# A change to a kernel

A Trainium2 kernel in raw Bass. Each change is traced through the code before it is run; then its result is given, and at the end why.

## The inputs

From the reference program:

~~~python
kernel_name = 'mk_adaln_attn_ffn_d1_seqx_r8_47e517'
~~~

The reference program's inputs, by name, type and shape:

~~~text
x: float32 [4, 256, 256]
fside_BxSxS_0: float32 [4, 256, 256]
cond_512: float32 [4, 64]
L0_cond_w: float32 [256]
L0_cond_u: float32 [256]
L0_attn_W_K: float32 [16, 128, 256]
L0_attn_W_Q: float32 [16, 128, 256]
L0_attn_W_V: float32 [16, 128, 256]
L0_attn_W_O: float32 [256, 2048]
L0_cond2_w: float32 [256]
L0_cond2_u: float32 [256]
L0_ffn_gate_w: float32 [8, 256]
L0_ffn_expert_w: float32 [8, 256, 256]
L0_ffn_expert_b: float32 [8, 256]
~~~

## The kernel

This version passes the check below. Parts that the changes do not touch are left out, as marked.

~~~python
import concourse.bass as bass
import concourse.mybir as mybir
from concourse.alu_op_type import AluOpType as ALU
ACT = mybir.ActivationFunctionType
AX = mybir.AxisListType
F32, F32R, U32 = mybir.dt.float32, mybir.dt.float32r, mybir.dt.uint32
P = 128
B, T, C = 4, 256, 256
TD = 64
H, DH = 16, 128
E = 8
CB = C // P
N = B * T
GROUPS, GH = 4, 4
TT = T // P
SLOT_Q, SLOT_K, SLOT_V, SLOT_O = range(4)
EXPERT_SLOTS = (SLOT_V, SLOT_Q, SLOT_K, SLOT_O)
SCALE = float(DH) ** -0.5
MASKED = -1e10
HUGE = 3.0e38
LIMIT = 30.0
EXP_LIMIT = 10686474581524.463
BLOCKS = [(g, b) for b in range(B) for g in (0, 1)] + [(g, b) for g in (2, 3) for b in range(B)]
UNITS = GH * len(BLOCKS)
LAST_BLOCK = [max(i for i, (g, _) in enumerate(BLOCKS) if g == group) for group in range(GROUPS)]
CONDS = [(b, w) for w in (0, 1) for b in range(B)]
COND_START = (None, None, 5, 13, 21, 29, 37, 45)
COND_DVE, COND_ACT, COND_POOL = (13, 13), (9, 7), (5, 5)
DVE_PLACES = {"min": (-3, "E"), "xd": (0, "M"), "xn": (1, "M"), "gd": (2, "M"), "gn": (3, "M"), "den": (4, "M"),
              "r0": (5, "M"), "r1": (6, "M"), "y": (7, "M")}
ACT_PLACES = {"exps": (-2, "E"), "sxd": (0, "E"), "sxn": (1, "E"), "e1": (2, "E"), "yhi": (7, "E")}
POOL_PLACES = {"ekv": 0, "clamp": 2, "den": 3, "eukv": 4, "num": 5, "y_low": 8}
DVE_FIRST = {"xd": (0, "M"), "xn": (0, "E"), "gd": (1, "M"), "gn": (1, "E"), "den": (2, "M"), "r0": (2, "E"), "r1": (3, "M"), "y": (4, "M")}
ACT_FIRST = {"sxd": (0, "E"), "sxn": (1, "M"), "e1": (1, "E"), "yhi": (4, "E")}
POOL_FIRST = {"ekv": 0, "clamp": 1, "den": 2, "eukv": 3, "num": 4, "y_low": 5}
REFILL = {1: (("qk", 0, 0), ("qk", 1, 1), ("v", 0, 1), ("qk", 2, 2), ("v", 1, 2), ("qk", 3, 3), ("o", 0, 5), ("o", 1, 8)),
# ... lines 37 to 39 left out
SHARES_ACT = (2, 3)
GATE_STEPS = 14
WARM = 5
def cond_base(n, per_kind):
    return sum(per_kind[CONDS[m][1]] for m in range(2 - n % 2, n, 2))
def build(nc, ctx, ap):
    def sb(name, shape, dt):
        return ctx.enter_context(nc.sbuf_tensor(name, shape, dt))
    def sem(name):
        return ctx.enter_context(nc.semaphore(name))
# ... lines 50 to 53 left out
    ones = sb("ones", [TD, P], F32)
    gate_w = sb("gate_w", [P, CB, E], F32)
    expert_b = sb("expert_b", [E, C], F32)
    identf = sb("identf", [P, P], F32)
    negmask = sb("negmask", [P, 2, P], F32)
    iota = sb("iota", [P, E], F32)
    tf = sb("tf", [P, B], F32)
    tdec = sb("tdec", [P, B], F32)
    tout = sb("tout", [P, B], F32)
    thalf = sb("thalf", [P, B], F32)
    ew = sb("ew", [P, 2, CB], F32)
    decay = sb("decay", [P, 2, CB, B], F32)
    rest = sb("rest", [P, 2, CB, B], F32)
    tiles = sb("tiles", [P, 2, 7, CB, T], F32)
    num2 = sb("num2", [P, B, CB, T], F32)
    y2 = sb("y2", [P, B, CB, T], F32)
    y_hi = sb("y_hi", [P, B, CB, T], F32R)
    y_lo = sb("y_lo", [P, B, CB, T], F32R)
    raw = sb("raw", [P, 4, CB, GH * DH], F32)
    w_hi = sb("w_hi", [P, 2, 4, CB, GH * DH], F32R)
    w_lo = sb("w_lo", [P, 2, 4, CB, GH * DH], F32R)
    qk = sb("qk", [P, 2, 2, 2 * T], F32R)
    qk_hi, qk_lo = qk[:, :, 0], qk[:, :, 1]
    v_hi = sb("v_hi", [P, 2, TT, GH * DH], F32R)
    v_lo = sb("v_lo", [P, 2, TT, GH * DH], F32R)
    first_mask = sb("first_mask", [P, 2, P], F32)
    ntop = sb("ntop", [P, 2, 2], F32)
    ssum = sb("ssum", [P, 2, 2], F32)
    rsum = sb("rsum", [P, 2, 2], F32)
    prob = sb("prob", [P, 2, 3 * P], F32)
    pT = sb("pT", [P, 2, 2, 4 * P], F32R)
    z_hi = sb("z_hi", [P, 2, GH, T], F32R)
    z_lo = sb("z_lo", [P, 2, GH, T], F32R)
    logit = sb("logit", [P, TT, E], F32)
    best = sb("best", [P, TT, E], F32)
    besti = sb("besti", [P, TT, E], U32)
    bestf = sb("bestf", [P, TT, E], F32)
    gap = sb("gap", [P, TT], F32)
    gexp = sb("gexp", [P, TT], F32)
    gden = sb("gden", [P, TT], F32)
    gw1 = sb("gw1", [P, TT], F32)
# ... lines 95 to 98 left out
    def ps(name):
        return ctx.enter_context(nc.psum_tensor(name, [P, 512], F32))
# ... lines 101 to 103 left out
    psT = ps("psT")
    psZ = ps("psZ")
    psO = ps("psO")
    psE = [psQK[1], psS[0], psS[1], psQK[0]]
    psB = [psQK[0], psT, psZ, psO]
    psG = psV
    psL = [psV, psQK[0], psV, psV]
    ts = psO[:, 0:B]
    in_temb, in_wu, in_late = sem("in_temb"), sem("in_wu"), sem("in_late")
    in_f0, in_f1, in_f23, in_x0, in_x1, in_x23 = (sem(f"in_{n}") for n in ("f0", "f1", "f23", "x0", "x1", "x23"))
    raw_v, raw_qk, raw_o = sem("raw_v"), sem("raw_qk"), sem("raw_o")
    consts, const_step, ones_set, tsummed = sem("consts"), sem("const_step"), sem("ones_set"), sem("tsummed")
    pre_dve, pre_act = sem("pre_dve"), sem("pre_act")
    f_dve, f_act = sem("f_dve"), sem("f_act")
    c_dve, c_act, c_pool = ([sem(f"c_{n}{k}") for k in range(2)] for n in ("dve", "act", "pool"))
    yhi_done, ylo_done = sem("yhi_done"), sem("ylo_done")
    whi_v, whi_qk, whi_o = sem("whi_v"), sem("whi_qk"), sem("whi_o")
    wlo_v, wlo_qk, wlo_o = sem("wlo_v"), sem("wlo_qk"), sem("wlo_o")
    qk_done, qk_hi_done, qk_ready = sem("qk_done"), sem("qk_hi_done"), sem("qk_ready")
    v_done, v_hi_done, v_ready = sem("v_done"), sem("v_hi_done"), sem("v_ready")
    scored, masked, maxed, exped, recipd, shared = (sem(n) for n in ("scored", "masked", "maxed", "exped", "recipd", "shared"))
    turned, pT_hi_done, pT_ready = sem("turned"), sem("pT_hi_done"), sem("pT_ready")
    pv_done, z_hi_done, z_ready = sem("pv_done"), sem("z_hi_done"), sem("z_ready")
    o_done, x_added = sem("o_done"), sem("x_added")
    tanh_done, y2_done, y2hi_done, y2lo_done = (sem(n) for n in ("tanh_done", "y2_done", "y2hi_done", "y2lo_done"))
    logits_done, gate_step, gate_soft, gates_done = (sem(n) for n in ("logits_done", "gate_step", "gate_soft", "gates_done"))
    gT_done, gT_copied, based, base_added = (sem(n) for n in ("gT_done", "gT_copied", "based", "base_added"))
    expert_done, expert_half, expert_read, stored = (sem(n) for n in ("expert_done", "expert_half", "expert_read", "stored"))
    block = ctx.enter_context(nc.Block())
    EK, EUK, EKV, XD, XN, GD, GN = range(7)
    gatesT = tiles[0:E, 0, XD:XN + 1].rearrange("e i c n -> e (i c) n")
    def cols(t, b):
        return t[:, b]
    def halves(bank):
        return bank[:].rearrange("p (c n) -> p c n", c=2)
    f_ek, f_ekv, f_euk, f_eukv = (halves(bank) for bank in (psQK[0], psQK[1], psS[0], psT))
    f_xd, f_xn = [psV[:, 0:T], psS[1][:, 0:T]], [psZ[:, 0:T], psO[:, 0:T]]
    t0 = tiles[:, 0]
    f_e1 = t0[:, XD]
    def w_view(t, kind, part):
        if kind == "qk":
            return t[:, SLOT_Q:SLOT_K + 1, :, part * DH:(part + 1) * DH]
        return t[:, SLOT_V if kind == "v" else SLOT_O, part]
    PARTS = {"qk": GH, "v": 2, "o": 2}
    def landed_f(b):
        return (in_f0, in_f1, in_f23, in_f23)[b]
    def landed_x(b):
        return (in_x0, in_x1, in_x23, in_x23)[b]
    @block.sync
    def _(sp):
        def load_qk(g):
            if g:
                sp.wait_ge(wlo_qk, g * GH)
            sp.dma_start(raw[:, SLOT_Q:SLOT_K + 1], ap["weights"][g, :, SLOT_Q:SLOT_K + 1]).then_inc(raw_qk, 16)
        def load_v(g):
            if g:
                sp.wait_ge(wlo_v, g * 2)
            sp.dma_start(raw[:, SLOT_V], ap["weights"][g, :, SLOT_V]).then_inc(raw_v, 16)
        def load_o(g):
            if g:
                sp.wait_ge(wlo_o, g * 2)
            sp.dma_start(raw[:, SLOT_O], ap["weights"][g, :, SLOT_O]).then_inc(raw_o, 16)
        def load_f(lo, hi, landed):
            sp.dma_start(fT[:, lo:hi], ap["fT"][:, lo:hi]).then_inc(landed, 16)
        def load_x(lo, hi, landed):
            sp.dma_start(xT[:, lo:hi], ap["xT"][:, lo:hi]).then_inc(landed, 16)
# ... lines 170 to 178 left out
        load_x(2, 4, in_x23)
        sp.dma_start(gate_w[:], ap["gate_w"]).then_inc(in_late, 16)
        sp.dma_start(expert_b[:], ap["expert_b"]).then_inc(in_late, 16)
        for g in range(1, GROUPS + 1):
# ... lines 183 to 191 left out
    def _(pool):
        pool.memset(ones[:], 1.0).then_inc(ones_set, 1)
        pool.memset(identf[:], 0.0).then_inc(const_step, 1)
        pool.memset(negmask[:], 0.0).then_inc(const_step, 1)
        pool.wait_ge(const_step, 2)
        pool.affine_select(out=identf[:], in_=identf[:], compare_op=ALU.not_equal, fill=1.0, base=0,
                           pattern=[[-1, P]], channel_multiplier=1).then_inc(consts, 1)
        pool.affine_select(out=negmask[:, 1], in_=negmask[:, 1], compare_op=ALU.is_ge, fill=MASKED, base=0,
                           pattern=[[-1, P]], channel_multiplier=1).then_inc(consts, 1)
        pool.memset(pT[:, :, :, 0:P].bitcast(F32), 0.0).then_inc(consts, 1)
        for e in range(E):
            pool.memset(iota[:, e:e + 1], float(e)).then_inc(consts, 1)
        def refill(kind, g, part):
            hi, lo = {"v": (whi_v, wlo_v), "qk": (whi_qk, wlo_qk), "o": (whi_o, wlo_o)}[kind]
            pool.wait_ge(hi, g * PARTS[kind] + part + 1)
            pool.tensor_tensor(w_view(w_lo[:, g % 2], kind, part), w_view(raw, kind, part),
                               w_view(w_hi[:, g % 2], kind, part).bitcast(F32), ALU.subtract).then_inc(lo, 1)
        def products(n):
            b, w = CONDS[n]
            k, d0, a0, p0 = n % 2, cond_base(n, COND_DVE), cond_base(n, COND_ACT), cond_base(n, COND_POOL)
            t, f = tiles[:, n % 2], cols(fT, b)
            def ekv():
                pool.wait_ge(c_act[k], a0 + 1)
                pool.tensor_tensor(t[:, EKV], t[:, EK], f, ALU.mult).then_inc(c_pool[k], 1)
            def clamp():
                pool.wait_ge(c_act[k], a0 + 3)
                pool.tensor_scalar(t[:, EUK], t[:, EUK], EXP_LIMIT, None, ALU.min).then_inc(c_pool[k], 1)
            def den():
                pool.wait_ge(c_dve[k], d0 + 7)
                pool.wait_ge(c_pool[k], p0 + 2)
                pool.tensor_tensor(t[:, XD], t[:, EUK], t[:, GD], ALU.add).then_inc(c_pool[k], 1)
            def eukv():
                pool.wait_ge(c_dve[k], d0 + 5)
                pool.tensor_tensor(t[:, EKV], t[:, EUK], f, ALU.mult).then_inc(c_pool[k], 1)
            def num():
                pool.wait_ge(c_dve[k], d0 + 9)
                pool.wait_ge(c_pool[k], p0 + 4)
                pool.tensor_tensor(t[:, XN], t[:, GN], t[:, EKV], ALU.add).then_inc(c_pool[k], 1)
            return {"ekv": ekv, "clamp": clamp, "den": den, "eukv": eukv, "num": num, "y_low": lambda: y_low(n)}
        def shares(u):
            k = u % 2
            pool.wait_ge(recipd, u + 1)
            pool.tensor_scalar(prob[:, k, 0:P], prob[:, k, 0:P], rsum[:, k, 0:1], None, ALU.mult)
            pool.tensor_scalar(prob[:, k, P:3 * P], prob[:, k, P:3 * P], rsum[:, k, 1:2], None, ALU.mult).then_inc(shared, 1)
        def y_low(n):
            b, k = CONDS[n][0], n % 2
            pool.wait_ge(yhi_done, b)
            pool.tensor_tensor(cols(y_lo, b), tiles[:, k, XN], cols(y_hi, b).bitcast(F32), ALU.subtract).then_inc(ylo_done, 1)
        def y2_low(b):
            pool.wait_ge(y2hi_done, b + 1)
            pool.tensor_tensor(cols(y_lo, b), cols(y2, b), cols(y_hi, b).bitcast(F32), ALU.subtract).then_inc(y2lo_done, 1)
        work = {}
        def at(u, f, *args):
            work.setdefault(u, []).append((f, args))
        for n in range(1, len(CONDS)):
            pieces = products(n)
            for name, u in (POOL_FIRST if n == 1 else POOL_PLACES).items():
                if name != "y_low" or CONDS[n][1] == 0:
                    at(u if n == 1 else COND_START[n] + u, pieces[name])
        for g, places in REFILL.items():
            for kind, part, u in places:
                at(u + 1, refill, kind, g, part)
        at(58, y2_low, 0)
        at(62, y2_low, 1)
        for h in range(GH):
            refill("qk", 0, h)
        for kind in ("v", "o"):
            for part in range(2):
                refill(kind, 0, part)
        for u in range(UNITS):
            for f, args in work.get(u, ()):
                f(*args)
            if u not in SHARES_ACT:
                shares(u)
        y2_low(2)
        y2_low(3)
    @block.scalar
    def _(act):
        def refill(kind, g, part):
            landed, hi = {"v": (raw_v, whi_v), "qk": (raw_qk, whi_qk), "o": (raw_o, whi_o)}[kind]
            act.wait_ge(landed, g * 16 + 16)
            if g > 1:
                freed, per_block = {"v": (v_done, TT), "qk": (qk_done, GH), "o": (o_done, CB)}[kind]
                act.wait_ge(freed, per_block * (LAST_BLOCK[g - 2] + 1))
            act.activation(w_view(w_hi[:, g % 2], kind, part), w_view(raw, kind, part), ACT.Copy).then_inc(hi, 1)
        def scaled(x, w, c, b):
            return act.activation(x[:, 0:T - 1], x[:, 0:T - 1], ACT.Copy, scale=rest[:, w, c, b:b + 1])
        act.dma_start(temb[:], ap["temb"]).then_inc(in_temb, 16)
        act.dma_start(wu[:], ap["wu"]).then_inc(in_wu, 16)
# ... lines 281 to 286 left out
        act.wait_ge(f_dve, 1)
        act.activation(f_ek, t0[:, EK], ACT.Exp).then_inc(f_act, 1)
        for c in range(CB):
            act.activation(f_euk[:, c], fT[:, 0, c], ACT.Exp, bias=wu[:, 1, c:c + 1]).then_inc(f_act, 1)
# ... lines 291 to 297 left out
        act.wait_ge(in_x0, 16)
        act.activation(f_e1, cols(xT, 0), ACT.Exp, scale=-1.0).then_inc(f_act, 1)
        act.wait_ge(f_act, 8)
        act.activation(f_e1, f_e1, ACT.Copy, bias=1.0).then_inc(f_act, 1)
        for h in range(GH):
            refill("qk", 0, h)
        for part in range(2):
            refill("v", 0, part)
        def cond(n):
            b, w = CONDS[n]
            k, d0, a0, p0 = n % 2, cond_base(n, COND_DVE), cond_base(n, COND_ACT), cond_base(n, COND_POOL)
            t = tiles[:, k]
            def exps():
                act.wait_ge(c_dve[k], d0 + 1)
                act.activation(t[:, EK], t[:, EK], ACT.Exp).then_inc(c_act[k], 1)
                for c in range(CB):
                    act.activation(t[:, EUK, c], fT[:, b, c], ACT.Exp,
                                   bias=wu[:, 2 * w + 1, c:c + 1]).then_inc(c_act[k], 1)
            def sxd():
                for c in range(CB):
                    act.wait_ge(c_dve[k], d0 + 2 + c)
                    scaled(t[:, XD, c], w, c, b).then_inc(c_act[k], 1)
            def sxn():
                for c in range(CB):
                    act.wait_ge(c_dve[k], d0 + 4 + c)
                    scaled(t[:, XN, c], w, c, b).then_inc(c_act[k], 1)
            def e1():
                act.wait_ge(landed_x(b), 16)
                act.wait_ge(c_dve[k], d0 + 3)
                act.wait_ge(c_pool[k], p0 + 1)
                act.activation(t[:, EK], cols(xT, b), ACT.Exp, scale=-1.0).then_inc(c_act[k], 1)
                act.wait_ge(c_act[k], a0 + 8)
                act.activation(t[:, EK], t[:, EK], ACT.Copy, bias=1.0).then_inc(c_act[k], 1)
            def yhi():
                act.wait_ge(c_dve[k], d0 + 13)
                act.activation(cols(y_hi, b), t[:, XN], ACT.Copy).then_inc(yhi_done, 1)
            return {"exps": exps, "sxd": sxd, "sxn": sxn, "e1": e1, "yhi": yhi}
        def tanh(b):
            act.wait_ge(x_added, 13 + b)
            if b < 2:
                act.wait_ge(c_dve[b], cond_base(6 + b, COND_DVE) + COND_DVE[1])
            else:
                act.wait_ge(y2_done, b - 1)
            act.activation(tiles[:, b % 2, EK], cols(xT, b), ACT.Tanh, scale=0.5).then_inc(tanh_done, 1)
        def y2_high(b):
            act.wait_ge(y2_done, b + 1)
            act.activation(cols(y_hi, b), cols(y2, b), ACT.Copy).then_inc(y2hi_done, 1)
        def base_copy(b):
            act.wait_ge(based, b + 1)
            if b == 0:
                act.wait_ge(c_dve[1], cond_base(7, COND_DVE) + COND_DVE[1])
            act.activation(acc[:, b], psB[b][:].rearrange("p (t n) -> p t n", t=TT),
                           ACT.Copy).then_inc(base_added, 1)
        def gate_exp(b):
            act.wait_ge(gate_step, b * GATE_STEPS + 4)
            act.activation(gexp[:], gap[:], ACT.Exp).then_inc(gate_soft, 1)
        def gates_copy(b):
            act.wait_ge(gT_done, b + 1)
            act.activation(gatesT[:, b], psG[0:E, T // 2:T // 2 + T], ACT.Copy).then_inc(gT_copied, 1)
        def qk_high(u):
            act.wait_ge(qk_done, u + 1)
            if u > 1:
                act.wait_ge(scored, u - 1)
            act.activation(qk_hi[:, u % 2], psQK[u % 2][:], ACT.Copy).then_inc(qk_hi_done, 1)
        def v_high(i, t):
            act.wait_ge(v_done, TT * i + t + 1)
            if i > 1:
                act.wait_ge(pv_done, GH * (i - 1))
            act.activation(v_hi[:, i % 2, t], psV[:], ACT.Copy).then_inc(v_hi_done, 1)
        def exps(u):
            k = u % 2
            for n, (q, lo, hi) in enumerate(((1, P, 3 * P), (0, 0, P))):
                act.wait_ge(maxed, 2 * u + n + 1)
                ins = act.activation(prob[:, k, lo:hi], prob[:, k, lo:hi], ACT.Exp, scale=-1.0,
                                     bias=ntop[:, k, q:q + 1], accum_out=ssum[:, k, q:q + 1])
            ins.then_inc(exped, 1)
        def shares(u):
            k = u % 2
            act.wait_ge(recipd, u + 1)
            act.activation(prob[:, k, 0:P], prob[:, k, 0:P], ACT.Copy, scale=rsum[:, k, 0:1])
            act.activation(prob[:, k, P:3 * P], prob[:, k, P:3 * P], ACT.Copy, scale=rsum[:, k, 1:2]).then_inc(shared, 1)
        def pT_high(u):
            act.wait_ge(turned, u + 1)
            if u > 1:
                act.wait_ge(pv_done, u - 1)
            act.activation(pT[:, u % 2, 0, P:4 * P], psT[:, 0:3 * P], ACT.Copy).then_inc(pT_hi_done, 1)
        def z_high(u):
            i, h = u // GH, u % GH
            act.wait_ge(pv_done, u + 1)
            if i > 1:
                act.wait_ge(o_done, CB * (i - 1))
            act.activation(z_hi[:, i % 2, h], psZ[:, 0:T], ACT.Copy).then_inc(z_hi_done, 1)
        work = {}
        def at(u, place, f, *args):
            work.setdefault((u, place), []).append((f, args))
        for n in range(1, len(CONDS)):
            pieces = cond(n)
            for name, (u, place) in (ACT_FIRST if n == 1 else ACT_PLACES).items():
                if name not in ("e1", "yhi") or CONDS[n][1] == 0:
                    at(u if n == 1 else COND_START[n] + u, place, pieces[name])
        for g, places in REFILL.items():
            for kind, part, u in places:
# ... lines 400 to 409 left out
        def do(u, place):
            for f, args in work.get((u, place), ()):
                f(*args)
        for c in range(CB):
            act.wait_ge(f_dve, 18 + 4 * c)
            act.activation(y_hi[:, 0, c], f_xn[c], ACT.Copy).then_inc(f_act, 1)
        for part in range(2):
            refill("o", 0, part)
# ... lines 418 to 450 left out
    def _(dve):
        dve.wait_ge(in_f0, 16)
        dve.tensor_scalar(t0[:, EK], cols(fT, 0), LIMIT, None, ALU.min).then_inc(f_dve, 1)
        dve.wait_ge(pre_act, 3)
        dve.tensor_scalar(tf[:], tf[:], 1.0, None, ALU.add).then_inc(pre_dve, 1)
        dve.wait_ge(pre_dve, 1)
        dve.reciprocal(tf[:], tf[:]).then_inc(pre_dve, 1)
        dve.wait_ge(pre_dve, 2)
        dve.tensor_scalar(tdec[:], tf[:], 0.5, 0.5, ALU.mult, ALU.add).then_inc(pre_dve, 1)
        dve.wait_ge(pre_dve, 3)
        for c in range(CB):
            dve.tensor_scalar(decay[:, 0, c], tdec[:], ew[:, 0, c:c + 1], None, ALU.mult).then_inc(pre_dve, 1)
        def dec(w, c, b):
            return decay[:, w, c, b:b + 1].to_broadcast([P, T])
        def forward(out, x, w, c, b):
            return dve.tensor_tensor_scan(out, dec(w, c, b), x, 0.0, ALU.mult, ALU.add)
        def backward(out, x, w, c, b):
            return dve.tensor_tensor_scan(out[:, ::-1], dec(w, c, b), x[:, ::-1], 0.0, ALU.mult, ALU.add)
        dve.wait_ge(pre_dve, 5)
        dve.wait_ge(f_act, 1)
        for c in range(CB):
            forward(f_xd[c], f_ek[:, c], 0, c, 0).then_inc(f_dve, 1)
        dve.tensor_tensor(f_ekv, f_ek, cols(fT, 0), ALU.mult).then_inc(f_dve, 1)
        for c in range(CB):
            dve.tensor_scalar(decay[:, 1, c], tdec[:], ew[:, 1, c:c + 1], None, ALU.mult).then_inc(pre_dve, 1)
        dve.wait_ge(pre_dve, 7)
        dve.tensor_scalar(rest[:], decay[:], -1.0, 1.0, ALU.mult, ALU.add).then_inc(pre_dve, 1)
        dve.wait_ge(pre_dve, 8)
        dve.scalar_tensor_tensor(rest[:], decay[:], 1.0, rest[:], ALU.add, ALU.mult).then_inc(pre_dve, 1)
        dve.wait_ge(f_dve, 4)
        for c in range(CB):
            forward(f_xn[c], f_ekv[:, c], 0, c, 0).then_inc(f_dve, 1)
        for c in range(CB):
            dve.wait_ge(f_act, 4 + c)
            backward(t0[:, GD, c], f_xd[c], 0, c, 0).then_inc(f_dve, 1)
        dve.wait_ge(f_act, 3)
        dve.scalar_tensor_tensor(f_eukv, f_euk, EXP_LIMIT, cols(fT, 0), ALU.min, ALU.mult).then_inc(f_dve, 1)
        for c in range(CB):
            dve.wait_ge(f_act, 6 + c)
            backward(t0[:, GN, c], f_xn[c], 0, c, 0).then_inc(f_dve, 1)
        dve.tensor_scalar(tout[:], tf[:], 0.2, 0.8, ALU.mult, ALU.add).then_inc(pre_dve, 1)
        for c in range(CB):
            dve.wait_ge(f_dve, 7 + c)
            dve.scalar_tensor_tensor(f_xd[c], f_euk[:, c], EXP_LIMIT, t0[:, GD, c], ALU.min, ALU.add).then_inc(f_dve, 1)
        dve.wait_ge(pre_dve, 10)
        dve.tensor_scalar(thalf[:], tout[:], 0.5, None, ALU.mult).then_inc(pre_dve, 1)
        dve.wait_ge(f_act, 9)
        for c in range(CB):
            dve.wait_ge(f_dve, 12 + c)
            dve.scalar_tensor_tensor(f_xd[c], f_xd[c], 1e-8, f_e1[:, c], ALU.max, ALU.mult).then_inc(f_dve, 1)
        def first_y(c):
            dve.tensor_tensor(f_xn[c], f_eukv[:, c], t0[:, GN, c], ALU.add).then_inc(f_dve, 1)
            dve.wait_ge(f_dve, 17 + 4 * c)
            dve.scalar_tensor_tensor(f_xn[c], f_xn[c], tout[:, 0:1], t0[:, GD, c], ALU.mult, ALU.mult).then_inc(f_dve, 1)
        def first_y_low(c):
            dve.wait_ge(f_act, 10 + c)
            dve.tensor_tensor(y_lo[:, 0, c], f_xn[c], y_hi[:, 0, c].bitcast(F32), ALU.subtract).then_inc(f_dve, 1)
        def cond(n):
            b, w = CONDS[n]
            k, d0, a0, p0 = n % 2, cond_base(n, COND_DVE), cond_base(n, COND_ACT), cond_base(n, COND_POOL)
            t, f = tiles[:, k], cols(fT, b)
            def clamp():
                dve.wait_ge(landed_f(b), 16)
                if n == 2:
                    dve.wait_ge(f_dve, 23)
                if n > 2:
                    dve.wait_ge(c_dve[k], d0)
                    dve.wait_ge(c_act[k], a0)
                    dve.wait_ge(c_pool[k], p0)
                    if CONDS[n - 2][1] == 0:
                        dve.wait_ge(yhi_done, CONDS[n - 2][0])
                        dve.wait_ge(ylo_done, CONDS[n - 2][0])
                dve.tensor_scalar(t[:, EK], f, LIMIT, None, ALU.min).then_inc(c_dve[k], 1)
            def xd():
                dve.wait_ge(c_act[k], a0 + 1)
                for c in range(CB):
                    forward(t[:, XD, c], t[:, EK, c], w, c, b).then_inc(c_dve[k], 1)
            def xn():
                dve.wait_ge(c_pool[k], p0 + 1)
                for c in range(CB):
                    forward(t[:, XN, c], t[:, EKV, c], w, c, b).then_inc(c_dve[k], 1)
            def gd():
                for c in range(CB):
                    dve.wait_ge(c_act[k], a0 + 4 + c)
                    backward(t[:, GD, c], t[:, XD, c], w, c, b).then_inc(c_dve[k], 1)
            def gn():
                for c in range(CB):
                    dve.wait_ge(c_act[k], a0 + 6 + c)
                    backward(t[:, GN, c], t[:, XN, c], w, c, b).then_inc(c_dve[k], 1)
            def den():
                dve.wait_ge(c_pool[k], p0 + 3)
                if w == 0:
                    dve.wait_ge(c_act[k], a0 + 9)
                    dve.scalar_tensor_tensor(t[:, XD], t[:, XD], 1e-8, t[:, EK], ALU.max, ALU.mult).then_inc(c_dve[k], 1)
                else:
                    dve.tensor_scalar(t[:, XD], t[:, XD], 1e-8, None, ALU.max).then_inc(c_dve[k], 1)
            def recip(c):
                dve.wait_ge(c_dve[k], d0 + 10)
                dve.reciprocal(t[:, GD, c], t[:, XD, c]).then_inc(c_dve[k], 1)
            def y():
                dve.wait_ge(c_pool[k], p0 + 5)
                dve.wait_ge(c_dve[k], d0 + 12)
                if w == 0:
                    dve.scalar_tensor_tensor(t[:, XN], t[:, XN], tout[:, b:b + 1], t[:, GD], ALU.mult, ALU.mult).then_inc(c_dve[k], 1)
                else:
                    dve.scalar_tensor_tensor(cols(num2, b), t[:, XN], thalf[:, b:b + 1], t[:, GD], ALU.mult, ALU.mult).then_inc(c_dve[k], 1)
            return {"min": clamp, "xd": xd, "xn": xn, "gd": gd, "gn": gn, "den": den,
                    "r0": lambda: recip(0), "r1": lambda: recip(1), "y": y}
        def y2_last(b):
            n = 4 + b
            dve.wait_ge(c_dve[n % 2], cond_base(n, COND_DVE) + COND_DVE[1])
            dve.wait_ge(tanh_done, b + 1)
            dve.scalar_tensor_tensor(cols(y2, b), tiles[:, b % 2, EK], 1.0, cols(num2, b), ALU.add, ALU.mult).then_inc(y2_done, 1)
        def maxima(u):
            k = u % 2
            if u > 1:
                dve.wait_ge(turned, u - 1)
            dve.wait_ge(scored, u + 1)
            dve.tensor_tensor(first_mask[:, k], psS[k][:, P:2 * P], negmask[:, 1], ALU.add).then_inc(masked, 1)
            dve.tensor_tensor_reduce(prob[:, k, P:3 * P], psS[k][:, 2 * P:4 * P], negmask[:].rearrange("p a n -> p (a n)"),
                                     -SCALE, HUGE, ALU.add, ALU.min, ntop[:, k, 1:2]).then_inc(maxed, 1)
            dve.wait_ge(masked, u + 1)
            dve.tensor_tensor_reduce(prob[:, k, 0:P], psS[k][:, 0:P], first_mask[:, k], -SCALE, HUGE,
                                     ALU.add, ALU.min, ntop[:, k, 0:1]).then_inc(maxed, 1)
        def reciprocals(u):
            dve.wait_ge(exped, u + 1)
            dve.reciprocal(rsum[:, u % 2], ssum[:, u % 2]).then_inc(recipd, 1)
        def qk_low(u):
            dve.wait_ge(qk_hi_done, u + 1)
            dve.tensor_tensor(qk_lo[:, u % 2], psQK[u % 2][:], qk_hi[:, u % 2].bitcast(F32), ALU.subtract).then_inc(qk_ready, 1)
        def v_low(i, t):
            dve.wait_ge(v_hi_done, TT * i + t + 1)
            dve.tensor_tensor(v_lo[:, i % 2, t], psV[:], v_hi[:, i % 2, t].bitcast(F32), ALU.subtract).then_inc(v_ready, 1)
        def pT_low(u):
            k = u % 2
            dve.wait_ge(pT_hi_done, u + 1)
            dve.tensor_tensor(pT[:, k, 1, P:4 * P], psT[:, 0:3 * P], pT[:, k, 0, P:4 * P].bitcast(F32),
                              ALU.subtract).then_inc(pT_ready, 1)
        def z_low(u):
            i, h = u // GH, u % GH
            dve.wait_ge(z_hi_done, u + 1)
            dve.tensor_tensor(z_lo[:, i % 2, h], psZ[:, 0:T], z_hi[:, i % 2, h].bitcast(F32),
                              ALU.subtract).then_inc(z_ready, 1)
        def add_output(i):
            b = BLOCKS[i][1]
            dve.wait_ge(o_done, CB * (i + 1))
            dve.tensor_tensor(cols(xT, b), halves(psO), cols(xT, b), ALU.add).then_inc(x_added, 1)
        def gate_first(b):
            n = b * GATE_STEPS
            dve.wait_ge(logits_done, b + 1)
            if b:
                dve.wait_ge(gates_done, b)
# ... lines 603 to 606 left out
            dve.wait_ge(gate_step, n + 3)
            dve.tensor_tensor(gap[:], best[:, :, 1], best[:, :, 0], ALU.subtract).then_inc(gate_step, 1)
            for t in range(TT):
                dve.max_index(besti[:, t], best[:, t], logit[:, t]).then_inc(gate_step, 1)
            dve.wait_ge(gate_step, n + 6)
            dve.tensor_copy(bestf[:], besti[:]).then_inc(gate_step, 1)
        def gate_last(b):
            n = b * GATE_STEPS
            dve.wait_ge(gate_soft, b + 1)
            dve.tensor_scalar(gden[:], gexp[:], 1.0, None, ALU.add).then_inc(gate_step, 1)
            dve.wait_ge(gate_step, n + 8)
            dve.reciprocal(gw1[:], gden[:]).then_inc(gate_step, 1)
            dve.wait_ge(gate_step, n + 9)
            dve.tensor_tensor(gw2[:], gexp[:], gw1[:], ALU.mult).then_inc(gate_step, 1)
            dve.wait_ge(gate_step, n + 10)
            for t in range(TT):
                dve.tensor_scalar(gates[:, b, t], iota[:], bestf[:, t, 0:1], gw1[:, t:t + 1], ALU.is_equal, ALU.mult).then_inc(gate_step, 1)
                dve.tensor_scalar(gsec[:, t], iota[:], bestf[:, t, 1:2], gw2[:, t:t + 1], ALU.is_equal, ALU.mult).then_inc(gate_step, 1)
            dve.wait_ge(gate_step, n + GATE_STEPS)
            dve.tensor_tensor(gates[:, b], gates[:, b], gsec[:], ALU.add).then_inc(gates_done, 1)
        def add_experts(j):
            b, slot, t = j // 8, j // TT % 4, j % TT
# ... lines 629 to 635 left out
            for e in range(2):
                part, g = psE[j % 4][:, e * C:(e + 1) * C], gates[:, b, t, 2 * slot + e:2 * slot + e + 1]
                if e:
                    dve.wait_ge(expert_half, j + 1)
                dve.scalar_tensor_tensor(a, part, g, a, ALU.mult, ALU.add).then_inc(expert_read if e else expert_half, 1)
        work = {}
        def at(u, place, f, *args):
            work.setdefault((u, place), []).append((f, args))
# ... lines 644 to 656 left out
        def do(u, place):
            for f, args in work.get((u, place), ()):
                f(*args)
        dve.wait_ge(f_dve, 14)
        dve.reciprocal(t0[:, GD, 0], f_xd[0]).then_inc(f_dve, 1)
        first_y(0)
        dve.wait_ge(f_dve, 15)
        dve.reciprocal(t0[:, GD, 1], f_xd[1]).then_inc(f_dve, 1)
        first_y_low(0)
        first_y(1)
        first_y_low(1)
        cond(1)["min"]()
        dve.wait_ge(consts, 3 + E)
        qk_low(0)
        qk_low(1)
        for u in range(UNITS):
            maxima(u)
            do(u, "M")
            reciprocals(u)
            i, h = u // GH, u % GH
            if h < TT:
                v_low(i, h)
            if u + 2 < UNITS:
                qk_low(u + 2)
            if 2 <= u:
# ... lines 682 to 708 left out
    def _(pe):
        def three(out, pairs, first=True, last=True):
            n = len(pairs)
            for k, ((ah, al), (bh, bl)) in enumerate(pairs):
                pe.matmul(out, ah, bh, start=first and k == 0, stop=False)
                pe.matmul(out, ah, bl, start=False, stop=False)
                ins = pe.matmul(out, al, bh, start=False, stop=last and k == n - 1)
            return ins
        def both(hi, lo, *index):
            return hi[index], lo[index]
        ALL = slice(None)
        def y_waits(b):
            if b == 0:
                pe.wait_ge(f_dve, 23)
            else:
                pe.wait_ge(ylo_done, b)
        def project_qk_half(u, c):
            (g, b), h = BLOCKS[u // GH], u % GH
            for j, slot in enumerate((SLOT_Q, SLOT_K)):
                ins = three(psQK[u % 2][:, j * T:(j + 1) * T],
                            [(both(w_hi, w_lo, ALL, g % 2, slot, c, slice(h * DH, (h + 1) * DH)),
                              both(y_hi, y_lo, ALL, b, c))], c == j == 0, c == j == CB - 1)
            return ins
        def project_qk(u):
            (g, b), h = BLOCKS[u // GH], u % GH
            pe.wait_ge(wlo_qk, g * GH + h + 1)
            y_waits(b)
            pe.wait_ge(qk_ready, u - 1)
            for c in range(CB):
                ins = project_qk_half(u, c)
            ins.then_inc(qk_done, 1)
        def project_v(i, t):
            g, b = BLOCKS[i]
            pe.wait_ge(wlo_v, 2 * (g + 1))
            y_waits(b)
            if TT * i + t:
                pe.wait_ge(v_ready, TT * i + t)
            if i == len(BLOCKS) - 1:
                pe.wait_ge(gate_step, 1)
            three(psV[:], [(both(y_hi, y_lo, ALL, b, c, slice(t * P, (t + 1) * P)),
                            both(w_hi, w_lo, ALL, g % 2, SLOT_V, c)) for c in range(CB)]).then_inc(v_done, 1)
        def scores(u):
            k = u % 2
            pe.wait_ge(qk_ready, u + 1)
            if u > 1:
                pe.wait_ge(maxed, 2 * (u - 1))
            for q, part in enumerate((qk_hi, qk_lo)):
                pe.matmul(psS[k][:, 0:T], part[:, k, 0:P], qk[:, k, :, T:T + P], start=q == 0, stop=q == 1)
            three(psS[k][:, T:2 * T], [(both(qk_hi, qk_lo, ALL, k, slice(P, T)),
                                        both(qk_hi, qk_lo, ALL, k, slice(T, 2 * T)))]).then_inc(scored, 1)
        def turn(u):
            pe.wait_ge(shared, u + 1)
            if u:
                pe.wait_ge(pT_ready, u)
            for n, c in enumerate((2, 0, 1)):
                ins = pe.transpose(psT[:, n * P:(n + 1) * P], prob[:, u % 2, c * P:(c + 1) * P], identf[:])
            ins.then_inc(turned, 1)
        def values(u):
            i, h, k = u // GH, u % GH, u % 2
            pe.wait_ge(pT_ready, u + 1)
            pe.wait_ge(v_ready, TT * (i + 1))
            if u:
                pe.wait_ge(z_ready, u)
            three(psZ[:, 0:T],
                  [(both(v_hi, v_lo, ALL, i % 2, kb, slice(h * DH, (h + 1) * DH)),
                    (pT[:, k, 0, (1 - kb) * T:(2 - kb) * T], pT[:, k, 1, (1 - kb) * T:(2 - kb) * T]))
                   for kb in range(TT)]).then_inc(pv_done, 1)
        def output(i, c):
            g = BLOCKS[i][0]
            pe.wait_ge(wlo_o, 2 * (g + 1))
            pe.wait_ge(z_ready, GH * (i + 1))
            if i:
                pe.wait_ge(x_added, i)
            o_hi, o_lo = (t[:, g % 2, SLOT_O].rearrange("p c n -> p (c n)").rearrange("p (h n) -> p h n", h=GH) for t in (w_hi, w_lo))
            three(psO[:, c * T:(c + 1) * T], [(both(o_hi, o_lo, ALL, h, slice(c * P, (c + 1) * P)),
                                               both(z_hi, z_lo, ALL, i % 2, h)) for h in range(GH)]).then_inc(o_done, 1)
        def logits(b):
            bank = psL[b]
            if b == 0:
                pe.wait_ge(in_late, 32)
                pe.wait_ge(v_ready, TT * (len(BLOCKS) - 1))
            elif b == 1:
                pe.wait_ge(qk_ready, UNITS - 1)
            elif b == 2:
                pe.wait_ge(gT_copied, 2)
            else:
                pe.wait_ge(gate_step, 2 * GATE_STEPS + 1)
            pe.wait_ge(y2_done, b + 1)
            for t in range(TT):
                o = (b * TT + t) * E
                for c in range(CB):
                    ins = pe.matmul(bank[:, o:o + E], y2[:, b, c, t * P:(t + 1) * P], gate_w[:, c], start=c == 0, stop=c == CB - 1)
            ins.then_inc(logits_done, 1)
        def gates_turn(b):
            pe.wait_ge(gates_done, b + 1)
            if b == 0:
                pe.wait_ge(v_ready, TT * len(BLOCKS))
            elif b == 1:
                pe.wait_ge(gT_copied, 1)
            elif b == 2:
                pe.wait_ge(gate_step, 3 * GATE_STEPS + 1)
            else:
                pe.wait_ge(gT_copied, 3)
            for t in range(TT):
                ins = pe.transpose(psG[0:E, (t + 1) * P:(t + 2) * P], gates[:, b, t], identf[:])
            ins.then_inc(gT_done, 1)
        def base(b):
            out = psB[b]
            if b == 0:
                pe.wait_ge(gate_step, GATE_STEPS + 1)
            elif b == 1:
                pe.wait_ge(pT_ready, UNITS)
            elif b == 2:
                pe.wait_ge(z_ready, UNITS)
            pe.wait_ge(x_added, 13 + b)
            pe.wait_ge(gT_copied, b + 1)
# ... lines 825 to 828 left out
            for t in range(TT):
                ins = pe.matmul(out[:, t * C:(t + 1) * C], gatesT[:, b, t * P:(t + 1) * P], expert_b[:],
                                start=False, stop=t == TT - 1)
            ins.then_inc(based, 1)
        def experts(j):
            b, slot, t = j // 8, j // TT % 4, j % TT
            if j > 3:
                pe.wait_ge(expert_read, j - 3)
            elif j == 0:
                pe.wait_ge(qk_ready, UNITS)
                pe.wait_ge(wlo_v, 2 * (GROUPS + 1))
                pe.wait_ge(wlo_qk, (GROUPS + 1) * GH)
                pe.wait_ge(wlo_o, 2 * (GROUPS + 1))
            elif j == 3:
                pe.wait_ge(base_added, 1)
            else:
                pe.wait_ge(maxed, 2 * (UNITS + j - 2))
            pe.wait_ge(y2lo_done, b + 1)
            three(psE[j % 4][:], [(both(y_hi, y_lo, ALL, b, c, slice(t * P, (t + 1) * P)),
                                   both(w_hi, w_lo, ALL, GROUPS % 2, EXPERT_SLOTS[slot], c)) for c in range(CB)]).then_inc(expert_done, 1)
        pe.wait_ge(ones_set, 1)
        pe.wait_ge(in_temb, 16)
        pe.matmul(ts, ones[:], temb[:], start=True, stop=True).then_inc(tsummed, 1)
        pe.wait_ge(consts, 3 + E)
        pe.wait_ge(f_dve, 7)
        for n in range(WARM):
            for c in range(CB):
                pe.matmul(psQK[0][:, c * T:(c + 1) * T], identf[:], fT[:, 0, c], start=True, stop=True)
        pe.wait_ge(wlo_qk, 2)
        pe.wait_ge(f_dve, 20)
        project_qk_half(0, 0)
        project_qk_half(1, 0)
        y_waits(0)
        project_qk_half(0, 1).then_inc(qk_done, 1)
        project_qk_half(1, 1).then_inc(qk_done, 1)
        project_v(0, 0)
        for u in range(UNITS):
            i, h = u // GH, u % GH
            scores(u)
# ... lines 868 to 907 left out
    def channels_first(a):
        return np.ascontiguousarray(a.reshape(B, T, CB, P).transpose(3, 0, 2, 1))
    def by_channel(a):
        return a.reshape(a.shape[0], CB, P).transpose(2, 1, 0)
# ... lines 912 to 931 left out
def kernel(**inputs):
# ... lines 933 to 938 left out
    aps = {n: nc.dram_tensor("in_" + n, a.shape, F32, kind="ExternalInput").ap() for n, a in arrays.items()}
    aps["out"] = nc.dram_tensor("out", (N, C), F32, kind="ExternalOutput").ap()
# ... lines 941 to 945 left out
~~~

## The check

Each version is built for the chip and then run in the instruction-level simulator with its race detector on. The run must end, and the outputs must be finite and agree with the reference within bounds. A version can fail by a data race, a semaphore race, a deadlock, NaN or inf, wrong values, a read of memory that it has not written, or a refusal by the build. The simulator fills memory that was never written with NaN and refuses most reads of bytes that still belong to an earlier tile.

## Change 1, to the kernel above

~~~diff
--- before.py
+++ after.py
@@ -66,7 +66,6 @@
     rest = sb("rest", [P, 2, CB, B], F32)
     tiles = sb("tiles", [P, 2, 7, CB, T], F32)
     num2 = sb("num2", [P, B, CB, T], F32)
-    y2 = sb("y2", [P, B, CB, T], F32)
     y_hi = sb("y_hi", [P, B, CB, T], F32R)
     y_lo = sb("y_lo", [P, B, CB, T], F32R)
     raw = sb("raw", [P, 4, CB, GH * DH], F32)
@@ -81,8 +80,9 @@
     ssum = sb("ssum", [P, 2, 2], F32)
     rsum = sb("rsum", [P, 2, 2], F32)
     prob = sb("prob", [P, 2, 3 * P], F32)
-    pT = sb("pT", [P, 2, 2, 4 * P], F32R)
-    z_hi = sb("z_hi", [P, 2, GH, T], F32R)
+    pT = sb("pT", [P, 2, 2, 3 * P], F32R)
+    z_two = sb("z_two", [P, 2, GH, 2, T], F32R)
+    z_hi = z_two[:, :, :, 0]
     z_lo = sb("z_lo", [P, 2, GH, T], F32R)
     logit = sb("logit", [P, TT, E], F32)
     best = sb("best", [P, TT, E], F32)
@@ -123,7 +123,7 @@
     v_done, v_hi_done, v_ready = sem("v_done"), sem("v_hi_done"), sem("v_ready")
     scored, masked, maxed, exped, recipd, shared = (sem(n) for n in ("scored", "masked", "maxed", "exped", "recipd", "shared"))
     turned, pT_hi_done, pT_ready = sem("turned"), sem("pT_hi_done"), sem("pT_ready")
-    pv_done, z_hi_done, z_ready = sem("pv_done"), sem("z_hi_done"), sem("z_ready")
+    pv_done, z_hi_done, z_half, z_ready = (sem(n) for n in ("pv_done", "z_hi_done", "z_half", "z_ready"))
     o_done, x_added = sem("o_done"), sem("x_added")
     tanh_done, y2_done, y2hi_done, y2lo_done = (sem(n) for n in ("tanh_done", "y2_done", "y2hi_done", "y2lo_done"))
     logits_done, gate_step, gate_soft, gates_done = (sem(n) for n in ("logits_done", "gate_step", "gate_soft", "gates_done"))
@@ -134,6 +134,7 @@
     gatesT = tiles[0:E, 0, XD:XN + 1].rearrange("e i c n -> e (i c) n")
     def cols(t, b):
         return t[:, b]
+    y2 = [tiles[:, b % 2, GD + b // 2] for b in range(B)]
     def halves(bank):
         return bank[:].rearrange("p (c n) -> p c n", c=2)
     f_ek, f_ekv, f_euk, f_eukv = (halves(bank) for bank in (psQK[0], psQK[1], psS[0], psT))
@@ -198,7 +199,6 @@
                            pattern=[[-1, P]], channel_multiplier=1).then_inc(consts, 1)
         pool.affine_select(out=negmask[:, 1], in_=negmask[:, 1], compare_op=ALU.is_ge, fill=MASKED, base=0,
                            pattern=[[-1, P]], channel_multiplier=1).then_inc(consts, 1)
-        pool.memset(pT[:, :, :, 0:P].bitcast(F32), 0.0).then_inc(consts, 1)
         for e in range(E):
             pool.memset(iota[:, e:e + 1], float(e)).then_inc(consts, 1)
         def refill(kind, g, part):
@@ -233,13 +233,18 @@
             pool.wait_ge(recipd, u + 1)
             pool.tensor_scalar(prob[:, k, 0:P], prob[:, k, 0:P], rsum[:, k, 0:1], None, ALU.mult)
             pool.tensor_scalar(prob[:, k, P:3 * P], prob[:, k, P:3 * P], rsum[:, k, 1:2], None, ALU.mult).then_inc(shared, 1)
+        def z_last(u):
+            i, h = u // GH, u % GH
+            pool.wait_ge(z_half, u + 1)
+            pool.tensor_tensor(z_lo[:, i % 2, h], z_lo[:, i % 2, h].bitcast(F32), z_two[:, i % 2, h, 1].bitcast(F32),
+                               ALU.add).then_inc(z_ready, 1)
         def y_low(n):
             b, k = CONDS[n][0], n % 2
             pool.wait_ge(yhi_done, b)
             pool.tensor_tensor(cols(y_lo, b), tiles[:, k, XN], cols(y_hi, b).bitcast(F32), ALU.subtract).then_inc(ylo_done, 1)
         def y2_low(b):
             pool.wait_ge(y2hi_done, b + 1)
-            pool.tensor_tensor(cols(y_lo, b), cols(y2, b), cols(y_hi, b).bitcast(F32), ALU.subtract).then_inc(y2lo_done, 1)
+            pool.tensor_tensor(cols(y_lo, b), y2[b], cols(y_hi, b).bitcast(F32), ALU.subtract).then_inc(y2lo_done, 1)
         work = {}
         def at(u, f, *args):
             work.setdefault(u, []).append((f, args))
@@ -259,10 +264,14 @@
             for part in range(2):
                 refill(kind, 0, part)
         for u in range(UNITS):
+            if u >= 3:
+                z_last(u - 3)
             for f, args in work.get(u, ()):
                 f(*args)
             if u not in SHARES_ACT:
                 shares(u)
+        for u in range(UNITS - 3, UNITS):
+            z_last(u)
         y2_low(2)
         y2_low(3)
     @block.scalar
@@ -341,7 +350,7 @@
             act.activation(tiles[:, b % 2, EK], cols(xT, b), ACT.Tanh, scale=0.5).then_inc(tanh_done, 1)
         def y2_high(b):
             act.wait_ge(y2_done, b + 1)
-            act.activation(cols(y_hi, b), cols(y2, b), ACT.Copy).then_inc(y2hi_done, 1)
+            act.activation(cols(y_hi, b), y2[b], ACT.Copy).then_inc(y2hi_done, 1)
         def base_copy(b):
             act.wait_ge(based, b + 1)
             if b == 0:
@@ -380,13 +389,13 @@
             act.wait_ge(turned, u + 1)
             if u > 1:
                 act.wait_ge(pv_done, u - 1)
-            act.activation(pT[:, u % 2, 0, P:4 * P], psT[:, 0:3 * P], ACT.Copy).then_inc(pT_hi_done, 1)
+            act.activation(pT[:, u % 2, 0], psT[:, 0:3 * P], ACT.Copy).then_inc(pT_hi_done, 1)
         def z_high(u):
             i, h = u // GH, u % GH
             act.wait_ge(pv_done, u + 1)
             if i > 1:
                 act.wait_ge(o_done, CB * (i - 1))
-            act.activation(z_hi[:, i % 2, h], psZ[:, 0:T], ACT.Copy).then_inc(z_hi_done, 1)
+            act.activation(z_two[:, i % 2, h], halves(psZ), ACT.Copy).then_inc(z_hi_done, 1)
         work = {}
         def at(u, place, f, *args):
             work.setdefault((u, place), []).append((f, args))
@@ -560,7 +569,7 @@
             n = 4 + b
             dve.wait_ge(c_dve[n % 2], cond_base(n, COND_DVE) + COND_DVE[1])
             dve.wait_ge(tanh_done, b + 1)
-            dve.scalar_tensor_tensor(cols(y2, b), tiles[:, b % 2, EK], 1.0, cols(num2, b), ALU.add, ALU.mult).then_inc(y2_done, 1)
+            dve.scalar_tensor_tensor(y2[b], tiles[:, b % 2, EK], 1.0, cols(num2, b), ALU.add, ALU.mult).then_inc(y2_done, 1)
         def maxima(u):
             k = u % 2
             if u > 1:
@@ -584,13 +593,12 @@
         def pT_low(u):
             k = u % 2
             dve.wait_ge(pT_hi_done, u + 1)
-            dve.tensor_tensor(pT[:, k, 1, P:4 * P], psT[:, 0:3 * P], pT[:, k, 0, P:4 * P].bitcast(F32),
-                              ALU.subtract).then_inc(pT_ready, 1)
+            dve.tensor_tensor(pT[:, k, 1], psT[:, 0:3 * P], pT[:, k, 0].bitcast(F32), ALU.subtract).then_inc(pT_ready, 1)
         def z_low(u):
             i, h = u // GH, u % GH
             dve.wait_ge(z_hi_done, u + 1)
             dve.tensor_tensor(z_lo[:, i % 2, h], psZ[:, 0:T], z_hi[:, i % 2, h].bitcast(F32),
-                              ALU.subtract).then_inc(z_ready, 1)
+                              ALU.subtract).then_inc(z_half, 1)
         def add_output(i):
             b = BLOCKS[i][1]
             dve.wait_ge(o_done, CB * (i + 1))
@@ -666,7 +674,7 @@
         first_y(1)
         first_y_low(1)
         cond(1)["min"]()
-        dve.wait_ge(consts, 3 + E)
+        dve.wait_ge(consts, 2 + E)
         qk_low(0)
         qk_low(1)
         for u in range(UNITS):
@@ -768,11 +776,13 @@
             pe.wait_ge(pT_ready, u + 1)
             pe.wait_ge(v_ready, TT * (i + 1))
             if u:
-                pe.wait_ge(z_ready, u)
-            three(psZ[:, 0:T],
-                  [(both(v_hi, v_lo, ALL, i % 2, kb, slice(h * DH, (h + 1) * DH)),
-                    (pT[:, k, 0, (1 - kb) * T:(2 - kb) * T], pT[:, k, 1, (1 - kb) * T:(2 - kb) * T]))
-                   for kb in range(TT)]).then_inc(pv_done, 1)
+                pe.wait_ge(z_half, u)
+            heads = slice(h * DH, (h + 1) * DH)
+            second = psZ[:].rearrange("p (a n) -> p a n", a=2)[:, :, P:T]
+            pe.matmul(psZ[:], v_hi[:, i % 2, 0, heads], pT[:, k, :, P:3 * P], start=True, stop=False)
+            pe.matmul(psZ[:, 0:T], v_lo[:, i % 2, 0, heads], pT[:, k, 0, P:3 * P], start=False, stop=False)
+            pe.matmul(second, v_hi[:, i % 2, 1, heads], pT[:, k, :, 0:P], start=False, stop=False)
+            pe.matmul(second, v_lo[:, i % 2, 1, heads], pT[:, k, :, 0:P], start=False, stop=True).then_inc(pv_done, 1)
         def output(i, c):
             g = BLOCKS[i][0]
             pe.wait_ge(wlo_o, 2 * (g + 1))
@@ -797,7 +807,7 @@
             for t in range(TT):
                 o = (b * TT + t) * E
                 for c in range(CB):
-                    ins = pe.matmul(bank[:, o:o + E], y2[:, b, c, t * P:(t + 1) * P], gate_w[:, c], start=c == 0, stop=c == CB - 1)
+                    ins = pe.matmul(bank[:, o:o + E], y2[b][:, c, t * P:(t + 1) * P], gate_w[:, c], start=c == 0, stop=c == CB - 1)
             ins.then_inc(logits_done, 1)
         def gates_turn(b):
             pe.wait_ge(gates_done, b + 1)
@@ -849,7 +859,7 @@
         pe.wait_ge(ones_set, 1)
         pe.wait_ge(in_temb, 16)
         pe.matmul(ts, ones[:], temb[:], start=True, stop=True).then_inc(tsummed, 1)
-        pe.wait_ge(consts, 3 + E)
+        pe.wait_ge(consts, 2 + E)
         pe.wait_ge(f_dve, 7)
         for n in range(WARM):
             for c in range(CB):
~~~

### Trace

1. Hunks in order.
 - `y2` buffer removed, later a list of views `tiles[:, b % 2, GD + b // 2]`.
 - `pT` shrinks to 3 blocks of P. `z_two` [P, 2, GH, 2, T] is new, with `z_hi` its index-0 view.
 - New semaphore `z_half`.
 - The Pool memset of `pT` goes, and the visible waits on `consts` drop to 2 + E.
 - Pool gains `z_last`, at the head of each trip from u = 3 plus a tail of three.
 - `y2_low`, `y2_high`, `y2_last` and `logits` use the new views.
 - `pT_high` and `pT_low` cover the whole of `pT`.
 - `z_high` copies both halves of `psZ`. `z_low` increments `z_half`.
 - `values` becomes four matmuls over all 512 columns of `psZ`.

2. Space per partition: `y2` frees 4·2·256·4 = 8 KiB, `pT` frees 2·2·128·4 = 2 KiB, and the z change adds 8 KiB. Net is 2 KiB less.

3. Do the `pT` blocks still meet the right values? `turn` places prob chunks (2, 0, 1). In `maxima`, chunk 0 is query block 0 on key block 0, and chunks 1 and 2 are query block 1 on key blocks 0 and 1. New `pT` is therefore [q1k1, q0k0, q1k0]. Key block 0 uses `P:3 * P` = [q0k0, q1k0]. Key block 1 uses `0:P` = q1k1, sent to columns `P:T` of each half. The old zero block contributed only to q0 with key block 1, so dropping it loses nothing.

4. Accumulation in `psZ`. Matmul 1, `start=True`, writes columns 0..511: v_hi0·p_hi at 0..255 and v_hi0·p_lo at 256..511. Matmul 2 adds v_lo0·p_hi at 0..255. Matmuls 3 and 4 add at 128..255 and 384..511, all written by matmul 1. The Trainium skill's PSUM page has a write without `first_mm` add where the bit is set, and one start clears the whole bank, so the single start is right. The output is 512 fp32, exactly one bank. Operands match in count: [P, 2, 256] into 512, [P, 2, 128] into 256. The extra v_lo1·p_lo term is harmless. Only matmul 4 has `stop=True`, over part of the columns; the same page says `last_mm` has no observable effect on hardware, so there the other columns still hold finished sums.

5. z arithmetic. `z_high` stores rounded low-column and high-column sums in `z_two[..., 0]` and `[..., 1]`. `z_low` forms psZ[0:T] − z_hi, and `z_last` adds index 1. So z_hi + z_lo is the sum of both halves. Rounding touches only small terms. The output of `z_last` is the F32R tensor `z_lo`; its inputs are SBUF bitcasts, legal for Pool, which never touches `psZ`.

6. Orders around z. `values(u)` waits `z_half` ≥ u: z_low(u−1) has finished, and it waited on `z_hi_done` ≥ u, so both `psZ` readers are done. `z_last(u)` waits `z_half` ≥ u+1; that increment follows `z_hi_done`, so index 1 is also visible. Rewriting at unit 8: z_high(8) waits `o_done` ≥ 2, i.e. `output(0, ...)`, which waited `z_ready` ≥ 4. That covers z_last(0..3) and the matmul reads. z_low(8) follows through `z_hi_done`. At the end, base(2) waits `z_ready` ≥ 64, covered by z_last(63), which implies every `psZ` read.

7. Could the new Pool waits close a cycle? Pool trip 6 starts with z_last(3), needed by output(0) through `z_ready` ≥ 4. To reach it Pool needs shares(5), hence recipd 6, hence scores(5). The question is whether PE issues output(0), or DVE its add, before scores(5) or reciprocals(5). The schedule lines (868 to 907, 682 to 708) are left out. The visible DVE `if 2 <= u:` fits a lag of two, so values(3) falls in trip 5, after `scores(5)`; with that lag no cycle exists.

8. Middle and last trips. y2_low(0) at Pool 58 needs `x_added` ≥ 13, thus `z_ready` ≥ 52, given by z_last(51) at trip 54. y2_low(1) at 62 needs `x_added` ≥ 14 and `z_ready` ≥ 56, given by z_last(55) at the head of 58. y2_low(2) needs block 14, z_last(59) at 62; y2_low(3) needs z_last(63), and the tail places it before both. Conditioning pieces on Pool wait for pieces that ACT and DVE place at the same or an earlier unit (`den` at 3 needs `gd` at 2), so z_last is not held by later work.

9. `y2` views: b = 0..3 map to slot 0 GD, slot 1 GD, slot 0 GN, slot 1 GN. `y2_last(0)` waits only on condition 4, while condition 6 also uses slot 0. Does it overwrite live data? It also waits `tanh_done` ≥ 1, and tanh(0) waits `cond_base(6, ...) + 13`, the end of condition 6. tanh(1) does the same for condition 7 and slot 1. The `y` piece itself waited for Pool's fifth increment, so Pool's reads of GD and GN are past. tanh(2) and tanh(3) write EK, which is outside GD and GN.

10. Later tenants of `tiles`. `gatesT` is slot 0, XD and XN, disjoint from the views. `acc` is defined in lines left out; `base_copy(0)` waits for condition 7 on slot 1, which hints at a view inside slot 1. It would need four 2 KiB rows out of EUK..GN. Rows 1 to 4 would miss the views; others could hit y2[1] or y2[3]. Nothing printed decides this, so it stays a residual doubt.

11. `consts`: two affine selects plus E iota memsets make 2 + E = 10. Both printed waits, DVE and PE, now ask 10, reachable and complete. No printed wait asks 11. With the zero block gone, every `pT` byte read is written first by `pT_high` or `pT_low`.

12. `pT_high(u)` still waits `pv_done` ≥ u−1, attached to the last of the four matmuls. TensorE matmuls complete in program order by the Trainium skill's TensorE page, so that increment covers all four reads. At u = 0 `psZ` still served `f_xn[0]`, but `y_waits(0)` on PE held `f_dve` ≥ 23, past its last reads on DVE. ACT's read is also covered, because `first_y_low` waited on it.

13. Names: `z_hi` is now an AP like `qk_hi`, indexed the same way in `both`. `y2[b]`, indexed as `y2[b][:, c, ...]`, has shape [P, CB, T]. All printed `cols(y2, b)` uses were replaced.

14. Weighing: no fault follows from the printed lines. The riskiest new access is `y2_last(0)` writing slot 0 GD while condition 6 shares that slot; tanh's wait on the end of condition 6 closes it. Hidden placement of `acc` and of `output` is the remaining risk, the first giving a race or wrong values, the second a deadlock. The forecast is a pass.

Verdict before the run: it passes the check (chance of passing: 77 in 100).

### Result

The version passed the check. It also gave the right result on a Trainium2 chip.

## Why change 1 passed

A near version failed with a data race:

~~~text
PsumBankConflict: PSUM bank conflict (core 0): DVE READ(psZ) and the earlier Activation READ(psZ) both use PSUM bank 6, partitions 0-31, and nothing orders them: the earlier instruction is Activation instruction #52 and engine DVE is only synchronized with Activation instructions through #51.
Prior Instruction I-785 : ACT Activation out=[dt.float32@z_more_set:[[512, 128], [1, 256]]] in=[dt.float32@psZ_set+256:[[512, 128], [1, 256]], 0, 1, 0] func=ActivationFunctionType.Copy  update:S[z_copied]++1
[cut]
~~~

From that version to this one (the hunks that bear on the fault; 6 others are left out):

~~~diff
--- before.py
+++ after.py
@@ -83,6 +82,6 @@
     prob = sb("prob", [P, 2, 3 * P], F32)
     pT = sb("pT", [P, 2, 2, 3 * P], F32R)
-    z_more = sb("z_more", [P, 2, T], F32)
-    z_hi = sb("z_hi", [P, 2, GH, T], F32R)
+    z_two = sb("z_two", [P, 2, GH, 2, T], F32R)
+    z_hi = z_two[:, :, :, 0]
     z_lo = sb("z_lo", [P, 2, GH, T], F32R)
     logit = sb("logit", [P, TT, E], F32)
@@ -125,5 +124,5 @@
     scored, masked, maxed, exped, recipd, shared = (sem(n) for n in ("scored", "masked", "maxed", "exped", "recipd", "shared"))
     turned, pT_hi_done, pT_ready = sem("turned"), sem("pT_hi_done"), sem("pT_ready")
-    pv_done, z_hi_done, z_half, z_copied, z_ready = (sem(n) for n in ("pv_done", "z_hi_done", "z_half", "z_copied", "z_ready"))
+    pv_done, z_hi_done, z_half, z_ready = (sem(n) for n in ("pv_done", "z_hi_done", "z_half", "z_ready"))
     o_done, x_added = sem("o_done"), sem("x_added")
     tanh_done, y2_done, y2hi_done, y2lo_done = (sem(n) for n in ("tanh_done", "y2_done", "y2hi_done", "y2lo_done"))
@@ -237,6 +237,5 @@
             i, h = u // GH, u % GH
             pool.wait_ge(z_half, u + 1)
-            pool.wait_ge(z_copied, u + 1)
-            pool.tensor_tensor(z_lo[:, i % 2, h], z_lo[:, i % 2, h].bitcast(F32), z_more[:, u % 2],
+            pool.tensor_tensor(z_lo[:, i % 2, h], z_lo[:, i % 2, h].bitcast(F32), z_two[:, i % 2, h, 1].bitcast(F32),
                                ALU.add).then_inc(z_ready, 1)
         def y_low(n):
@@ -397,8 +396,5 @@
             if i > 1:
                 act.wait_ge(o_done, CB * (i - 1))
-            act.activation(z_hi[:, i % 2, h], psZ[:, 0:T], ACT.Copy).then_inc(z_hi_done, 1)
-            if u > 1:
-                act.wait_ge(z_ready, u - 1)
-            act.activation(z_more[:, u % 2], psZ[:, T:2 * T], ACT.Copy).then_inc(z_copied, 1)
+            act.activation(z_two[:, i % 2, h], halves(psZ), ACT.Copy).then_inc(z_hi_done, 1)
         work = {}
         def at(u, place, f, *args):
@@ -782,5 +778,4 @@
             if u:
                 pe.wait_ge(z_half, u)
-                pe.wait_ge(z_copied, u)
             heads = slice(h * DH, (h + 1) * DH)
             second = psZ[:].rearrange("p (a n) -> p a n", a=2)[:, :, P:T]
~~~

The place that could most easily break is the read-out of `psZ`, where ACT and DVE share one PSUM bank. The rule comes from the PSUM skill page and the message: ACT and DVE may not access one bank × quadrant at once, reads against reads included, even at disjoint columns.

The near version had two ACT reads in `z_high`. The first incremented `z_hi_done`; the second, `act.activation(z_more[:, u % 2], psZ[:, T:2 * T], ACT.Copy)`, incremented `z_copied`. DVE's `z_low` waited only for `z_hi_done`, then read `psZ[:, 0:T]`. The message shows this: ACT #52 writes `z_more_set`, and DVE is synchronized only through #51. The waits on `z_copied` sat on Pool and PE, so they did not hold DVE.

Here one instruction, `act.activation(z_two[:, i % 2, h], halves(psZ), ACT.Copy).then_inc(z_hi_done, 1)`, reads all 512 columns. So `dve.wait_ge(z_hi_done, u + 1)` covers every ACT read. PE's `pe.wait_ge(z_half, u)` then implies both readers have finished before `psZ` is rewritten, and `z_half` also covers Pool's read of `z_two[..., 1]`.

The single `start=True` matmul writes the whole bank, so later matmuls add onto columns already set. The `y2` views are held by `tanh`, which waits for the ends of conditions 6 and 7.

The trace in hindsight. The forecast was right. Step 6 decided it: `z_low` waits for `z_hi_done`, which stands for the only ACT read of `psZ`, and `z_half` then releases PE. It argued reuse by PE and never posed ACT against DVE in one bank as its own question, though its chain closes that too.

Recounted: 2 KiB less space, `z_ready` 52, 56, 60 and 64, `consts` 10, `f_dve` 23.

Step 7 rested on left-out schedule lines and a guessed lag of two; step 10 rested on the left-out definition of `acc`. The pass settles that the check met no deadlock there and that `acc` does no detected harm to the `y2` views. The chip run gave the right result too.

To carry over. When a change widens what is read out of a PSUM bank, check that the semaphore count the other engine waits for covers the last read of that bank, even where the columns are disjoint and both accesses are reads.
